# A change to a kernel

A Trainium2 kernel in raw Bass. Each change is traced through the code before it is run; then its result is given, and at the end why.

## The inputs

From the reference program:

~~~python
kernel_name = 'mk_recurrent_d1_jaxref_r8_c19768'
_drawn_inputs = setup_inputs
def setup_inputs(seed: int=0):
    np.random.seed(seed)
    _w = jnp.asarray
    def _L0_attn_setup():
        import jax, jax.numpy as jnp
        import numpy as np
        B, S, E, H = (2, 256, 256, 16)
        NOPE, ROPE, VD = (128, 64, 128)
        QH = NOPE + ROPE
        LORA = 64
        ROPE_THETA = 10000.0
        EPS = 1e-06
        def _rope(xp, cos, sin):
            d2 = xp.shape[-1] // 2
            x1, x2 = (xp[..., :d2], xp[..., d2:])
            return jnp.concatenate([x1 * cos - x2 * sin, x2 * cos + x1 * sin], axis=-1)
        key = jax.random.key(seed)
        ks = jax.random.split(key, 5)
        sd = lambda n: 1.0 / np.sqrt(n)
        return {'x': jax.random.normal(ks[0], (B, S, E), jnp.float32), 'wq': jax.random.normal(ks[1], (E, H * QH), jnp.float32) * sd(E), 'wkv_a': jax.random.normal(ks[2], (E, LORA + ROPE), jnp.float32) * sd(E), 'wkv_b': jax.random.normal(ks[3], (LORA, H * (NOPE + VD)), jnp.float32) * sd(LORA), 'wo': jax.random.normal(ks[4], (H * VD, E), jnp.float32) * sd(H * VD), 'kv_norm_scale': jnp.ones((LORA,), jnp.float32)}
    _L0_attn_in = _L0_attn_setup()
    def _L0_ffn_setup():
        import jax, jax.numpy as jnp
        import numpy as np
        HIDDEN = 256
        INTER = 704
        B, S = (2, 256)
        def _ternary(key, shape):
            return jax.random.randint(key, shape, -1, 2).astype(jnp.float32)
        key = jax.random.key(seed)
        ks = jax.random.split(key, 7)
        x = jax.random.normal(ks[0], (B, S, HIDDEN), dtype=jnp.float32)
        gate_w = _ternary(ks[1], (INTER, HIDDEN))
        up_w = _ternary(ks[2], (INTER, HIDDEN))
        down_w = _ternary(ks[3], (HIDDEN, INTER))
        gate_s = jax.random.uniform(ks[4], (INTER,), minval=0.01, maxval=0.1, dtype=jnp.float32)
        up_s = jax.random.uniform(ks[5], (INTER,), minval=0.01, maxval=0.1, dtype=jnp.float32)
        down_s = jax.random.uniform(ks[6], (HIDDEN,), minval=0.01, maxval=0.1, dtype=jnp.float32)
        return {'x': x, 'gate_w': gate_w, 'up_w': up_w, 'down_w': down_w, 'gate_s': gate_s, 'up_s': up_s, 'down_s': down_s}
    _L0_ffn_in = _L0_ffn_setup()
    _d = {'L0_attn_x': _L0_attn_in['x'], 'L0_attn_wq': _L0_attn_in['wq'], 'L0_attn_wkv_a': _L0_attn_in['wkv_a'], 'L0_attn_wkv_b': _L0_attn_in['wkv_b'], 'L0_attn_wo': _L0_attn_in['wo'], 'L0_attn_kv_norm_scale': _L0_attn_in['kv_norm_scale'], 'L0_ffn_gate_w': _L0_ffn_in['gate_w'], 'L0_ffn_up_w': _L0_ffn_in['up_w'], 'L0_ffn_down_w': _L0_ffn_in['down_w'], 'L0_ffn_gate_s': _L0_ffn_in['gate_s'], 'L0_ffn_up_s': _L0_ffn_in['up_s'], 'L0_ffn_down_s': _L0_ffn_in['down_s']}
    _x0 = _d['L0_attn_x']
    _d['L0_attn_x'] = jax.random.normal(jax.random.fold_in(jax.random.key(seed), 1), (1, 2048, 256), dtype=_x0.dtype)
    del _x0
    return _d
def setup_inputs(seed=0):
    import zlib
    import numpy as np
    out = dict(_drawn_inputs(seed))
    spreads = {'L0_attn_kv_norm_scale': (1.0, 0.6)}
    factors = {'L0_ffn_up_s': 2.809}
    for name, (base, spread) in spreads.items():
        noise = np.random.default_rng([zlib.crc32(name.encode()), seed]).standard_normal(out[name].shape)
        drawn = base * np.exp(spread * noise) if base else spread * noise
        out[name] = jnp.asarray(drawn.astype(out[name].dtype))
    for name, factor in factors.items():
        out[name] = (out[name] * factor).astype(out[name].dtype)
    return out
~~~

## The kernel

This version passes the check below. Parts that the changes do not touch are left out, as marked.

~~~python
from contextlib import ExitStack
import concourse.bass as bass
import concourse.mybir as mybir
F32 = mybir.dt.float32
F32R = mybir.dt.float32r
F16 = mybir.dt.float16
BF16 = mybir.dt.bfloat16
ALU = mybir.AluOpType
ACT = mybir.ActivationFunctionType
AX = mybir.AxisListType
P = 128
S, E = 2048, 256
H, NOPE, ROPE, VD, LORA = 16, 128, 64, 128, 64
INTER = 704
EPS_LN, EPS_RMS = 1e-5, 1e-6
SCALE = float((NOPE + ROPE) ** -0.5)
MASKED = -3.0e38
NT = S // P
KE = E // P
BANK = 512
BLK = BANK // P
NG = NT // BLK
PAIRS = H // 2
QW = 2 * (NOPE + ROPE)
KVW = 2 * (NOPE + VD)
IT = -(-INTER // P)
SBANKS = 5
VW = 2 * LORA + 1
HALF = NT // 2
LAG = 2
PU = 2 * HALF
NU = PAIRS * PU
# ... lines 33 to 45 stand in the diff
def banks(u, m):
    n1 = -(-width(u, 1) // BANK)
    return (range(0, 2), range(2, 2 + n1), range(2 + n1, SBANKS))[m]
SPLIT, BY_ACT, BY_DVE = "split", "act", "dve"
# ... lines 50 to 61 left out
    def after(self, kind, name):
        return self.counts[self.at[name]][kind]
class Steps:
    def __init__(self, names):
        self.names = names
        self.index = {n: i + 1 for i, n in enumerate(names)}
# ... lines 68 to 106 stand in the diff
        else:
            jobs += [(name, pair + 1) for name in JOBS_NEXT.get(k, ())]
# ... lines 109 to 122 left out
def after(kind, name):
    return slots_of(name).after(kind, name)
GROUP_ORDER = (3, 0, 2, 1)
def rope(g):
    return [f"rope{g}.{i}" for i in range(3)]
def side(h, g):
    return [f"{h}{g}hi", f"{h}{g}lo"]
POOL_KEY = [[f"rms{n}"] + [f"kr{n}.{i}" for i in range(6)] for n in range(NG)]
# ... lines 131 to 163 stand in the diff
def group_no(g, pair):
    return NG * pair + GROUP_ORDER.index(g)
def scores_through(u, m=2):
    return 3 * u + m + 1
# ... lines 168 to 174 stand in the diff
        def sem(name):
            return ctx.enter_context(nc.semaphore(name))
        def sb(name, shape, dt=F32, where=ctx):
            return where.enter_context(nc.sbuf_tensor(name, shape, dt))
        xT_hi = sb("xT_hi", [P, KE, S], F32R)
        xT_lo = sb("xT_lo", [P, KE, S], F32R)
        acc = sb("acc", [P, NT, E])
        ident = sb("ident", [P, P])
# ... lines 183 to 205 stand in the diff
        wkva_sb = ub("wkva_sb", [P, KE, P])
# ... lines 207 to 213 stand in the diff
        sq = ub("sq", [P, BLK, LORA])
        krope_c = ub("krope_c", [P, NT, ROPE])
        krope_s = ub("krope_s", [P, NT, ROPE])
        krot = ub("krot", [P, NT, ROPE])
# ... lines 218 to 221 left out
        rstd = ub("rstd", [P, NT])
# ... lines 223 to 227 left out
        prob12 = ab("prob12", [P, 2, W12])
        hl0 = ab("hl0", [P, 2, 2 * W0], F16)
# ... lines 230 to 244 stand in the diff
        mask = ab("mask", [P, P], BF16)
        identb = ab("identb", [P, P], BF16)
# ... lines 247 to 253 left out
        up_raw = fb("up_raw", [P, 2, IT, E])
# ... lines 255 to 269 left out
        s_ps = ctx.enter_context(nc.psum_tensor("s_ps", [P, SBANKS, BANK], F32))
# ... lines 271 to 277 stand in the diff
        pool_done = sem("pool_done")
        dve_setup = sem("dve_setup")
# ... lines 280 to 286 stand in the diff
        turned0, turned12 = [[sem(f"turned{m}_even"), sem(f"turned{m}_odd")] for m in ("0", "12")]
        pv_done, recip_done, norm_done = sem("pv_done"), sem("recip_done"), sem("norm_done")
        ffn_loaded = sem("ffn_loaded")
# ... lines 290 to 295 left out
        def f32(ap):
            return ap.bitcast(F32)
# ... lines 298 to 300 left out
        def slot_bank(name):
            if name in SETUP.at:
                return setup_bank(SETUP.at[name])
            return slot_ps[:, MAIN.at[name] % 2, :]
# ... lines 305 to 322 left out
        def _(sp):
# ... lines 324 to 333 left out
            def load_ffn():
# ... lines 335 to 340 left out
                for w, src in enumerate((gate_s, up_s)):
                    with nc.allow_non_contiguous_dma(reason="scales, one value to a partition"):
                        sp.dma_start(up_scale[:, w, 0:whole], src[0:whole * P].rearrange("(t p) -> p t", p=P)).then_inc(ffn_loaded, 16)
                        sp.dma_start(up_scale[0:rest, w, whole:whole + 1], src[whole * P:INTER].rearrange("(p o) -> p o", o=1)).then_inc(ffn_loaded, 16)
# ... lines 345 to 364 stand in the diff
            def turn_first(u):
                sp.wait_ge(pool_done, POOL.after(("low", u)))
# ... lines 367 to 369 left out
            def turn_rest(u):
                sp.wait_ge(lo_dve, 2 * u + 2)
                if u >= 2:
                    sp.wait_ge(pv_done, scores_through(u - 2, 2))
# ... lines 374 to 401 stand in the diff
            yv = out[0].rearrange("(t p) d -> p t d", p=P)
            for u in range(2 * NG):
                sp.wait_ge(y_done, u + 1)
# ... lines 405 to 408 left out
        def _(pe_eng):
# ... lines 410 to 421 left out
            def exact(out_ap, parts):
                n = 3 * len(parts)
                i = 0
                for a_hi, a_lo, b_hi, b_lo in parts:
                    for a, b in ((a_hi, b_hi), (a_hi, b_lo), (a_lo, b_hi)):
                        last = nc.tensor.matmul(out_ap, a, b, start=(i == 0), stop=(i == n - 1))
                        i += 1
                return last
            def x_tile(t):
                return [(xT_hi[:, k, t * P:(t + 1) * P], xT_lo[:, k, t * P:(t + 1) * P]) for k in range(KE)]
            def prep_job(name, pair):
# ... lines 433 to 439 left out
                elif name == "wkvT":
                    pe_eng.wait_ge(pool_done, POOL.after(("wkvs", pair)))
                    for i in range(4):
                        last = nc.tensor.transpose(ps[:, i * P:(i + 1) * P], wkvs[:, i * P:(i + 1) * P], ident[:])
# ... lines 444 to 464 stand in the diff
                if name == "wvo":
                    pe_eng.wait_ge(wo_loaded, 16 * (pair + 1))
                    for h in range(2):
                        last = nc.tensor.matmul(ps[:, 0:E], wvT[:, pair % 2, h, :], wo_sb[:, h, :], start=(h == 0), stop=(h == 1))
                    last.then_inc(slot_ready, 1)
# ... lines 470 to 478 stand in the diff
                    for i, j in enumerate((2 * half + 1, 2 * half)):
                        c = slice(j * P, (j + 1) * P)
                        last = exact(ps[:, i * E:(i + 1) * E], [(oT_hi[:, c], oT_lo[:, c], wvo_hi[:], wvo_lo[:])])
# ... lines 482 to 496 left out
            def job(name):
                if name in FFN_PREP:
                    ffn_job(name)
                elif name[0].startswith("out") or name[0] == "wvo":
                    out_job(*name)
# ... lines 502 to 526 stand in the diff
                mm.then_inc(scores_ready, 1)
# ... lines 528 to 541 left out
            def setup_job(name):
# ... lines 543 to 549 left out
                elif name[0] == "kv":
                    pe_eng.wait_ge(wkva_done, 2)
                    pe_eng.wait_ge(dve_freed, after("dve", ("xT", n, KE - 1)))
# ... lines 553 to 563 stand in the diff
                nc.tensor.transpose(o_ps[:, 0:P], ident[:], ident[:])
# ... lines 565 to 619 left out
        def _(act):
            def copy(dst, src):
                return nc.scalar.activation(dst, src, ACT.Copy)
            def slot_of(name):
                act.wait_ge(slot_ready, after("ready", name))
                return slot_bank(name)
            def prep_job(name, pair):
# ... lines 627 to 629 left out
                elif name == "wkvT":
                    blocks = ps.rearrange("p (h v c) -> p h v c", h=2, v=2)
                    copy(wkT[:], blocks[:, :, 0, 0:LORA])
# ... lines 633 to 653 stand in the diff
                elif name.startswith("outT"):
                    copy(oT_hi[:], slot_of((name, pair))).then_inc(hi_done, 1)
            def ffn_job(name):
# ... lines 657 to 663 stand in the diff
                    copy(upT_hi[:, w, k, half * c:(half + 1) * c], ps[:, 0:c]).then_inc(hi_done, 1)
# ... lines 665 to 691 left out
            for name in SETUP_ORDER:
                if name[0] == "xT":
                    _, n, k = name
                    copy(xT_hi[:, k, n * BANK:(n + 1) * BANK], slot_of(name)).then_inc(hi_done, 1)
                elif name[0] == "kv":
# ... lines 697 to 704 stand in the diff
                if u < NU:
# ... lines 706 to 742 left out
        def _(dve):
            steps = [0]
            def then_wait(instruction):
                steps[0] += 1
                instruction.then_inc(dve_setup, 1)
                dve.wait_ge(dve_setup, steps[0])
            def lo_of(name, dst, hi, cols=slice(0, BANK)):
# ... lines 750 to 762 stand in the diff
                    return
# ... lines 764 to 781 left out
            def job(name):
                if name in FFN_PREP:
                    ffn_job(name)
                elif name[0].startswith("out") or name[0] == "wvo":
# ... lines 786 to 793 stand in the diff
                dve.wait_ge(scores_ready, scores_through(u, m))
# ... lines 795 to 801 left out
            def prob_low(u, m):
                w = width(u, m)
                both = halves_of(u, m)
                dve.wait_ge(prob_hi, scores_through(u, m))
# ... lines 806 to 819 stand in the diff
                for t in range(BLK * n, BLK * n + BLK):
                    last = nc.vector.bn_stats(stat[:, t, :], acc[:, t, :])
# ... lines 822 to 842 left out
            def values_and_keys(n):
                tiles = slice(BLK * n, BLK * n + BLK)
                dve.wait_ge(pool_done, POOL.after(f"rms{n}"))
                then_wait(nc.vector.tensor_tensor(kn[:, tiles, :], kraw[:, tiles, 0:LORA],
# ... lines 847 to 864 stand in the diff
            normalise_x(1)
            dve.wait_ge(consts_loaded, 64)
# ... lines 867 to 881 left out
            squares(2)
# ... lines 883 to 897 stand in the diff
                if u >= LAG + 1:
# ... lines 899 to 902 left out
                if u <= NU:
# ... lines 904 to 909 stand in the diff
                    row_max(u + 1, 2)
            def finish(u):
                tiles = slice(2 * u, 2 * u + 2)
# ... lines 913 to 933 left out
        def _(pool):
            def run(name, issue, *waits):
                value = POOL.after(name)
                if value > 1:
                    pool.wait_ge(pool_done, value - 1)
                for s, n in waits:
                    pool.wait_ge(s, n)
                issue().then_inc(pool_done, 1)
            def tt(dst, a, b, op):
                return lambda: nc.gpsimd.tensor_tensor(dst, a, b, op)
            def memset(ap, value):
                return lambda: nc.gpsimd.memset(ap, value)
# ... lines 946 to 956 stand in the diff
            def rope_step(name, pair):
                g, i = int(name[4]), int(name[6])
                n = group_no(g, pair)
# ... lines 960 to 981 stand in the diff
                elif name == "up_scale_zero":
                    run(name, memset(up_scale[:], 0.0))
                elif name == "down_zero":
                    run(name, memset(down_raw[:, :, INTER:IT * P], 0.0))
                elif name == "down_scaled":
# ... lines 987 to 1015 left out
            def key_scale(n):
                c = slice(BLK * n, BLK * n + BLK)
                run(f"rms{n}", tt(rms[:, c], ms_eps[:, c], minus_half[:], ALU.pow), (ms_ready, n + 1))
            def rotate_key(n):
# ... lines 1020 to 1026 stand in the diff
            run("ident", lambda: nc.gpsimd.affine_select(out=ident[:], in_=ident[:], compare_op=ALU.not_equal, fill=1.0,
                                                         base=0, pattern=[[-1, P]], channel_multiplier=1))
# ... lines 1029 to 1043 left out
            rotate_key(1)
            for name in rope(3):
                rope_step(name, 0)
            key_scale(2)
            rotate_key(2)
            for name in rope(0):
# ... lines 1050 to 1055 stand in the diff
                    step(name)
            for j in range(NG * IT):
# ... lines 1058 to 1083 left out
        args.append(nc.dram_tensor(name, (P, S), F32, kind="ExternalInput").ap())
# ... lines 1085 to 1088 left out
~~~

## The check

Each version is built for the chip and then run in the instruction-level simulator with its race detector on. The run must end, and the outputs must be finite and agree with the reference within bounds. A version can fail by a data race, a semaphore race, a deadlock, NaN or inf, wrong values, a read of memory that it has not written, or a refusal by the build. The simulator fills memory that was never written with NaN and refuses most reads of bytes that still belong to an earlier tile. The race detector takes semaphore waits and drains, with what follows from them, as order. Queue order serves between TensorE's matmuls and transposes, except in the row-tile case below; on another engine it does not order a compute instruction's write after an earlier compute instruction's read, whatever the distance. It also counts as data races, when nothing orders them, two engines on one PSUM bank and 32-partition quadrant, reads included; two matmuls from different row tiles of one tiling mode into one bank and quadrant; and two Pool instructions in which different Q7 cores both read or both write the same 16 partitions, the cores being counted from each operand's start partition. A wait on an engine's compute instruction covers its earlier compute instructions. Most reads of SBUF or PSUM bytes last written under another tensor's name are refused, padding included.

## Change 1, to the kernel above

~~~diff
--- before.py
+++ after.py
@@ -33,13 +33,15 @@
 W0 = HALF * P
 W12 = (HALF + 1) * P
 TILE_ORDER = [t for k in range(HALF) for t in (NT - 1 - k, k)]
+def step_of(u):
+    return u % PU // 2
 def tile_of(u, m):
-    k = u % HALF
+    k = step_of(u)
     return k if m == 2 else NT - 1 - k
 def head_of(u):
-    return u // HALF % 2
+    return u % 2
 def width(u, m):
-    k = u % HALF
+    k = step_of(u)
     return (W0, (HALF - k) * P, (k + 1) * P)[m]
 def first_key(m):
     return W0 if m == 1 else 0
@@ -68,39 +70,32 @@
     def after(self, name):
         return self.index[name]
 SETUP_ORDER = [("xT", 0, 0), ("xT", 0, 1), ("xT", 1, 0), ("xT", 1, 1), ("kv", 0), ("wqT", 0), ("xT", 2, 0), ("xT", 2, 1), ("kv", 1),
-               ("wkvT", 0), ("xT", 3, 0), ("xT", 3, 1), ("pe3", 0), ("kv", 2), ("wabs", 0), ("kv", 3), ("K", 0, "B"), ("K", 0, "A"),
-               ("pe0", 0), ("lat3", 0), ("K", 1, "B"), ("K", 1, "A"), ("lat0", 0), ("K", 2, "B"), ("K", 2, "A"),
-               ("K", 3, "B"), ("K", 3, "A")]
+               ("wkvT", 0), ("xT", 3, 0), ("xT", 3, 1), ("kv", 2), ("wabs", 0), ("kv", 3), ("qA3", 0), ("qB3", 0), ("K", 0), ("K", 1),
+               ("qA0", 0), ("K", 2), ("qB0", 0), ("K", 3)]
 WARM_UP = 44
 SETUP_BANKS = 6
 KIND = {"wqT": BY_ACT, "wkvT": BY_ACT, "wabs": SPLIT, "wvo": SPLIT, "xT": SPLIT, "K": SPLIT, "kv": BY_ACT}
-KIND.update({f"pe{g}": BY_ACT for g in range(NG)})
-KIND.update({f"lat{g}": SPLIT for g in range(NG)})
+KIND.update({f"q{h}{g}": SPLIT for h in "AB" for g in range(NG)})
 KIND.update({f"outT{q}": SPLIT for q in range(NG)})
 KIND.update({f"outP{q}{h}": BY_DVE for q in range(NG) for h in "ab"})
 FFN_UP = [("up", w, k, half) for w in range(2) for k in range(KE) for half in range(2)]
 FFN_DOWN = [("down", i) for i in range(IT // 2)]
 FFN_PREP = FFN_UP + FFN_DOWN
 KIND.update({"up": SPLIT, "down": SPLIT})
-JOBS_BEFORE = {0: ["outP0a", "outP0b"], 1: ["outT1"], 3: ["outP1a", "outP1b"], 4: ["outT2"], 6: ["outP2a", "outP2b"],
-               7: ["outT3"], 9: ["outP3a"], 10: ["outP3b"]}
-JOBS_OWN = {10: ["wvo"], 14: ["outT0"]}
-JOBS_NEXT = {2: ["wqT"], 5: ["pe3"], 7: ["wkvT"], 8: ["pe0"], 9: ["wabs"], 11: ["pe2", "lat3"], 12: ["lat0"], 13: ["pe1"],
-             14: ["lat2"], 15: ["lat1"]}
-JOBS_FIRST = {-1: ["pe2"], 0: ["pe1", "lat2"], 1: ["lat1"]}
-JOBS_OWN_LAST = {10: ["wvo"], 12: ["outT0"], 14: ["outP0a", "outP0b"]}
-FFN_COUNT = {7: 1, 8: 2, 9: 1, 11: 2, 12: 1, 13: 2, 15: 2}
-OUT_LAST = [(name, PAIRS - 1) for name in ("outT1", "outP1a", "outP1b", "outT2", "outP2a", "outP2b", "outT3", "outP3a", "outP3b")]
+JOBS_BEFORE = {2: ["outT3"], 4: ["outP3a", "outP3b"]}
+JOBS_OWN = {0: ["qA2"], 1: ["qB2"], 2: ["qA1"], 3: ["qB1"], 5: ["wvo"], 6: ["outT0"], 7: ["outP0a", "outP0b"], 10: ["outT1"],
+            12: ["outP1a", "outP1b"], 14: ["outT2"], 15: ["outP2a", "outP2b"]}
+JOBS_NEXT = {3: ["wqT"], 5: ["wkvT"], 6: ["wabs"], 8: ["qA3"], 9: ["qB3"], 10: ["qA0"], 11: ["qB0"]}
+FFN_COUNT = {8: 1, 9: 2, 10: 1, 11: 2, 13: 2, 14: 1, 15: 2}
+OUT_LAST = [(name, PAIRS - 1) for name in ("outP2a", "outP2b", "outT3", "outP3a", "outP3b")]
 def jobs_at(u):
     pair, k = divmod(u, PU)
     jobs = []
-    if u in JOBS_FIRST:
-        jobs += [(name, 0) for name in JOBS_FIRST[u]]
     if 0 <= u < NU:
         last = pair == PAIRS - 1
         if pair > 0:
             jobs += [(name, pair - 1) for name in JOBS_BEFORE.get(k, ())]
-        jobs += [(name, pair) for name in (JOBS_OWN_LAST if last else JOBS_OWN).get(k, ())]
+        jobs += [(name, pair) for name in JOBS_OWN.get(k, ()) if (name, pair) not in OUT_LAST]
         if last:
             done = sum(n for i, n in FFN_COUNT.items() if i < k)
             jobs += FFN_PREP[done:done + FFN_COUNT.get(k, 0)]
@@ -131,33 +126,22 @@
 POOL_W = ["wpe_hi", "wpe_lo", "wkvs"]
 POOL_SETUP = ["half", "ones", "ident0", "ident", "wkvs0", "wvT0", "v1", "identb", "mask0", "mask"] + [
     f"rstd{n}" for n in range(NG)] + [(w, 0) for w in POOL_W] + POOL_KEY[0] + POOL_KEY[1] + [(r, 0) for r in rope(3)] + POOL_KEY[2] + [
-    (r, 0) for r in rope(0)] + POOL_KEY[3]
-POOL_NEXT = {2: ["wpe_hi"], 3: ["wpe_lo"], 4: ["wkvs"], 7: rope(3)[:2], 8: [rope(3)[2], "A3hi"], 9: ["A3lo"], 10: rope(0)[:2],
-             11: [rope(0)[2], "A0hi"], 12: ["A0lo", "B3hi"], 13: ["B3lo", rope(2)[0]], 14: rope(2)[1:], 15: side("A", 2) + ["B0hi"]}
-POOL_OWN = {0: ["B0lo", rope(1)[0]], 1: rope(1)[1:], 2: side("A", 1), 3: side("B", 2), 4: side("B", 1)}
-POOL_FIRST = {0: side("B", 3) + side("B", 0), 1: rope(2), 2: side("A", 2) + rope(1)[:1], 3: rope(1)[1:] + side("A", 1),
-              5: side("B", 2), 6: side("B", 1)}
-POOL_NEXT_FIRST = {4: POOL_W}
-POOL_OWN_LAST = {0: ["B0lo", rope(1)[0]], 1: rope(1)[1:], 2: side("A", 1), 3: side("B", 2), 4: side("B", 1)}
-POOL_FFN = {4: ["up_zero", "up_scale_zero", "down_zero"], 6: ["up_scaled0"], 7: ["up_scaled1"], 8: ["down_scaled"]}
+    (r, 0) for r in rope(0)] + POOL_KEY[3] + [(r, 0) for r in side("B", 3) + side("B", 0)]
+POOL_NEXT = {1: ["wkvs"], 6: ["wpe_hi"], 7: ["wpe_lo"], 10: rope(3)[:1], 11: rope(3)[1:] + ["A3hi"], 12: ["A3lo", rope(0)[0], "B3hi"],
+             13: ["B3lo"] + rope(0)[1:], 14: side("A", 0), 15: side("B", 0)}
+POOL_OWN = {2: rope(2)[:1], 3: rope(2)[1:] + ["A2hi"], 4: ["A2lo", rope(1)[0], "B2hi"], 5: ["B2lo"] + rope(1)[1:], 6: side("A", 1),
+            7: side("B", 1)}
+POOL_FFN = {6: ["up_zero", "up_scale_zero", "down_zero"], 8: ["up_scaled0", "up_scaled1"], 9: ["down_scaled"]}
+ROPE_B_OWN, ROPE_B_NEXT = {4: 2, 6: 1}, {12: 3, 14: 0}
 def steps_at(u):
     pair, k = divmod(u, PU)
     last = pair == PAIRS - 1
-    own = POOL_FIRST if pair == 0 else POOL_OWN_LAST if last else POOL_OWN
-    steps = [(name, pair) for name in own.get(k, ())]
+    steps = [(name, pair) for name in POOL_OWN.get(k, ())]
     if last:
         steps += POOL_FFN.get(k, [])
     else:
-        late = {**{i: n for i, n in POOL_NEXT.items() if i > 4}, **POOL_NEXT_FIRST} if pair == 0 else POOL_NEXT
-        steps += [(name, pair + 1) for name in late.get(k, ())]
+        steps += [(name, pair + 1) for name in POOL_NEXT.get(k, ())]
     return steps
-TABLES_AT = {}
-for u in range(NU):
-    for name in steps_at(u):
-        if not isinstance(name, str) and name[0].startswith("rope") and name[0].endswith(".1"):
-            n = NG * name[1] + GROUP_ORDER.index(int(name[0][4])) + 1
-            if n < NG * PAIRS:
-                TABLES_AT[u + 1] = GROUP_ORDER[n % NG], n // NG
 POOL = Steps(POOL_SETUP + [name for u in range(NU) for name in [("low", u)] + steps_at(u)])
 def query_cols(g):
     return slice(g * BANK, (g + 1) * BANK)
@@ -168,7 +152,7 @@
 def queries_free(head, g, pair):
     if pair == 0:
         return 0
-    return scores_through((pair - 1) * PU + head * HALF + (HALF // 2 if g in (3, 0) else HALF) - 1)
+    return scores_through((pair - 1) * PU + (PU // 2 if g in (3, 0) else PU) - 2 + head)
 def mla_gated_ffn_kernel(nc, x, wq, wkv_a, wkv_b, wo, kv_scale, gate_w, up_w, down_w, gate_s, up_s,
                          down_s, cos_in, sin_in, cosT_in, sinT_in, out):
     with ExitStack() as ctx:
@@ -183,23 +167,29 @@
         attn = ExitStack()
         def ab(name, shape, dt=F32):
             return sb(name, shape, dt, attn)
-        cosT = ab("cosT", [P, BANK])
-        sinT = ab("sinT", [P, BANK])
+        cosT = ab("cosT", [P, S])
+        sinT = ab("sinT", [P, S])
         q_pe = ab("q_pe", [P, BANK])
         q_swap = ab("q_swap", [P, BANK])
         pe = ab("pe", [P, 2, BANK])
+        pe_b = ab("pe_b", [LORA, 2, BANK])
         wq_sb = ab("wq_sb", [P, KE, QW])
-        wpe_hi = ab("wpe_hi", [P, KE, 2, ROPE], F32R)
-        wpe_lo = ab("wpe_lo", [P, KE, 2, ROPE], F32R)
+        wc_hi = ab("wc_hi", [P, KE, 2, P], F32R)
+        wc_lo = ab("wc_lo", [P, KE, 2, P], F32R)
         wqT = ab("wqT", [P, 2, KE, P])
         wkvs = ab("wkvs", [P, KVW])
         wkT = ab("wkT", [P, 2, LORA])
-        QA_hi, QA_lo = ab("QA_hi", [P, S], F32R), ab("QA_lo", [P, S], F32R)
-        KA_hi, KA_lo = ab("KA_hi", [P, S], F32R), ab("KA_lo", [P, S], F32R)
-        KB_hi, KB_lo = ab("KB_hi", [P, S], F32R), ab("KB_lo", [P, S], F32R)
-        QB_hi, QB_lo = ab("QB_hi", [P, S], F32R), ab("QB_lo", [P, S], F32R)
-        Q_hi, Q_lo = [QA_hi, QB_hi], [QA_lo, QB_lo]
-        K_hi, K_lo = [KA_hi, KB_hi], [KA_lo, KB_lo]
+        wvT = ab("wvT", [P, 2, 2, P])
+        wo_sb = ab("wo_sb", [P, 2, E])
+        Q_hi, Q_lo = [[None, None], [None, None]], [[None, None], [None, None]]
+        for part, groups in enumerate(("30", "21")):
+            for head in range(2):
+                Q_hi[head][part] = ab(f"Q{'AB'[head]}{groups}_hi", [P, 2, BANK], F32R)
+                Q_lo[head][part] = ab(f"Q{'AB'[head]}{groups}_lo", [P, 2, BANK], F32R)
+        K_hi, K_lo = ab("K_hi", [P, S], F32R), ab("K_lo", [P, S], F32R)
+        def queries(q, head, g):
+            i = GROUP_ORDER.index(g)
+            return q[head][i // 2][:, i % 2, :]
         setup = ExitStack()
         def ub(name, shape, dt=F32):
             return sb(name, shape, dt, setup)
@@ -207,7 +197,7 @@
         wkva_hi = ub("wkva_hi", [P, KE, P], F32R)
         wkva_lo = ub("wkva_lo", [P, KE, P], F32R)
         kraw = ub("kraw", [P, NT, P])
-        kcat = ub("kcat", [P, NT, 3 * LORA])
+        kcat = ub("kcat", [P, NT, 2 * LORA])
         kn = ub("kn", [P, NT, LORA])
         cos_sb = ub("cos_sb", [P, NT, ROPE // 2])
         sin_sb = ub("sin_sb", [P, NT, ROPE // 2])
@@ -230,15 +220,11 @@
         hl12 = ab("hl12", [P, 2, 2 * W12], F16)
         pT0 = ab("pT0", [P, 2, 2 * HALF, P], F16)
         pT12 = ab("pT12", [P, 2, 2 * (HALF + 1), P], F16)
-        o_pair = ab("o_pair", [P, NT, P])
+        o_tiles = ab("o_tiles", [P, 2, BLK, P])
         oT_hi = ab("oT_hi", [P, BANK], F32R)
         oT_lo = ab("oT_lo", [P, BANK], F32R)
         v = ab("v", [P, NT, VW + 1], F16)
         ones = ab("ones", [P, 1])
-        wvT = ab("wvT", [P, 2, 2, P])
-        wo_sb = ab("wo_sb", [P, 2, E])
-        wabs_hi = ab("wabs_hi", [P, KE, P], F32R)
-        wabs_lo = ab("wabs_lo", [P, KE, P], F32R)
         wvo_hi = ab("wvo_hi", [P, E], F32R)
         wvo_lo = ab("wvo_lo", [P, E], F32R)
         scale_sb = ab("scale_sb", [LORA, 1])
@@ -271,7 +257,8 @@
         slot_ps = ctx.enter_context(nc.psum_tensor("slot_ps", [P, 2, BANK], F32))
         o_ps = ctx.enter_context(nc.psum_tensor("o_ps", [P, BANK], F32))
         x_loaded = [sem(f"x_loaded{n}") for n in range(NG)]
-        consts_loaded, tables_loaded = sem("consts_loaded"), sem("tables_loaded")
+        consts_loaded = sem("consts_loaded")
+        tables_loaded = [sem(f"tables_loaded{g}") for g in range(NG)]
         wq_loaded, wkv_loaded, wo_loaded = sem("wq_loaded"), sem("wkv_loaded"), sem("wo_loaded")
         slot_ready, hi_done = sem("slot_ready"), sem("hi_done")
         act_freed, dve_freed = sem("act_freed"), sem("dve_freed")
@@ -280,7 +267,7 @@
         xn_done, kcat_done, wkva_done = sem("xn_done"), sem("kcat_done"), sem("wkva_done")
         var_ready, ms_ready = sem("var_ready"), sem("ms_ready")
         queries_split = sem("queries_split")
-        swapped = sem("swapped")
+        swapped, rope_b = sem("swapped"), sem("rope_b")
         scores_ready, part_done, max_ready = sem("scores_ready"), sem("part_done"), sem("max_ready")
         exp_done, prob_hi = sem("exp_done"), sem("prob_hi")
         lo_dve = sem("lo_dve")
@@ -345,20 +332,17 @@
                 sp.dma_start(down_raw[:, :, 0:INTER], down_w.rearrange("(k p) i -> p k i", p=P)).then_inc(ffn_loaded, 16)
                 with nc.allow_non_contiguous_dma(reason="scales, one value to a partition"):
                     sp.dma_start(down_scale[:], down_s.rearrange("(k p) -> p k", p=P)).then_inc(ffn_loaded, 16)
-            def load_tables(g, pair):
-                n = group_no(g, pair)
-                if n >= 1:
-                    before = GROUP_ORDER[(n - 1) % NG], (n - 1) // NG
-                    sp.wait_ge(pool_done, POOL.after((f"rope{before[0]}.1", before[1])))
-                sp.dma_start(cosT[:], cosT_in[:, query_cols(g)]).then_inc(tables_loaded, 16)
-                sp.dma_start(sinT[:], sinT_in[:, query_cols(g)]).then_inc(tables_loaded, 16)
+            def load_tables(g):
+                sp.dma_start(cosT[:, query_cols(g)], cosT_in[:, query_cols(g)]).then_inc(tables_loaded[g], 16)
+                sp.dma_start(sinT[:, query_cols(g)], sinT_in[:, query_cols(g)]).then_inc(tables_loaded[g], 16)
             def swap(g, pair):
                 half = ROPE // 2
-                sp.wait_ge(act_freed, after("act", (f"pe{g}", pair)))
+                sp.wait_ge(hi_done, after("hi", (f"qB{g}", pair)))
                 n = group_no(g, pair)
                 if n >= 1:
                     before = GROUP_ORDER[(n - 1) % NG], (n - 1) // NG
                     sp.wait_ge(pool_done, POOL.after((f"rope{before[0]}.2", before[1])))
+                    sp.wait_ge(rope_b, n)
                 for i in range(4):
                     a, b = slice(i * half, (i + 1) * half), slice((i ^ 1) * half, (i ^ 1) * half + half)
                     sp.dma_start(q_swap[a, :], q_pe[b, :]).then_inc(swapped, 16)
@@ -374,28 +358,27 @@
                 sp.dma_start_transpose(pT12[:, u % 2], hl12[:, u % 2, :]).then_inc(turned12[u % 2], 16)
             load(0)
             load_wo(0)
-            load_tables(3, 0)
-            swap(3, 0)
-            load_tables(0, 0)
-            swap(0, 0)
-            load_tables(2, 0)
+            for g in GROUP_ORDER[:2]:
+                load_tables(g)
+            for g in GROUP_ORDER[:2]:
+                swap(g, 0)
+            for g in GROUP_ORDER[2:]:
+                load_tables(g)
             for u in range(NU):
                 pair, k = divmod(u, PU)
                 turn_first(u)
                 for name in jobs_at(u - 1):
-                    if name[0].startswith("pe"):
+                    if name[0].startswith("qB"):
                         swap(int(name[0][2:]), name[1])
-                if u in TABLES_AT:
-                    load_tables(*TABLES_AT[u])
                 turn_rest(u)
                 if pair < PAIRS - 1 and k == 0:
                     sp.wait_ge(slot_ready, after("ready", ("wabs", pair)))
                     sp.wait_ge(pool_done, POOL.after(("wpe_lo", pair)))
                     load(pair + 1)
-                if pair < PAIRS - 1 and k == 11:
+                if pair < PAIRS - 1 and k == 7:
                     sp.wait_ge(slot_ready, after("ready", ("wvo", pair)))
                     load_wo(pair + 1)
-                if pair == PAIRS - 1 and k == 5:
+                if pair == PAIRS - 1 and k == 6:
                     load_ffn()
             sp.wait_ge(pv_done, 3 * NU)
             sp.dma_start(x_in[:], xv).then_inc(x_again, 16)
@@ -444,21 +427,17 @@
                 elif name == "wabs":
                     pe_eng.wait_ge(act_freed, after("act", ("wkvT", pair)))
                     for k in range(KE):
-                        for h in (1, 0):
-                            c = k * P + (1 - h) * LORA
+                        for h in range(2):
+                            c = k * P + h * LORA
                             last = nc.tensor.matmul(ps[:, c:c + LORA], wqT[:, h, k, :], wkT[:, h, :], start=True, stop=True)
-                elif name.startswith("lat"):
+                else:
+                    h, g = "AB".index(name[1]), int(name[2])
                     pe_eng.wait_ge(dve_freed, after("dve", ("wabs", pair)))
-                    c = query_cols(int(name[3:]))
-                    last = exact(ps, [(wabs_hi[:, k, :], wabs_lo[:, k, :], xT_hi[:, k, c], xT_lo[:, k, c]) for k in range(KE)])
-                else:
-                    g = int(name[2:])
                     pe_eng.wait_ge(pool_done, POOL.after(("wpe_lo", pair)))
                     if pair == 0:
                         pe_eng.wait_ge(dve_freed, after("dve", ("xT", g, KE - 1)))
                     c = query_cols(g)
-                    last = exact(ps, [(wpe_hi[:, k, :, :].rearrange("p h c -> p (h c)"), wpe_lo[:, k, :, :].rearrange("p h c -> p (h c)"),
-                                       xT_hi[:, k, c], xT_lo[:, k, c]) for k in range(KE)])
+                    last = exact(ps, [(wc_hi[:, k, h, :], wc_lo[:, k, h, :], xT_hi[:, k, c], xT_lo[:, k, c]) for k in range(KE)])
                 last.then_inc(slot_ready, 1)
             def out_job(name, pair):
                 ps = slot((name, pair))
@@ -470,9 +449,9 @@
                     return
                 q = int(name[4])
                 if name.startswith("outT"):
-                    pe_eng.wait_ge(norm_done, pair * PU + HALF + 2 * q + 2)
+                    pe_eng.wait_ge(norm_done, pair * PU + 4 * q + 4)
                     for j in range(BLK):
-                        last = nc.tensor.transpose(ps[:, j * P:(j + 1) * P], o_pair[:, TILE_ORDER[4 * q + j], :], ident[:])
+                        last = nc.tensor.transpose(ps[:, j * P:(j + 1) * P], o_tiles[:, q % 2, j, :], ident[:])
                 else:
                     pe_eng.wait_ge(dve_freed, after("dve", (f"outT{q}", pair)))
                     half = "ab".index(name[5])
@@ -502,25 +481,25 @@
                 else:
                     prep_job(*name)
             def scores(u, m):
-                pair, k = divmod(u, HALF)
-                pair //= 2
+                pair, k = u // PU, step_of(u)
                 head, t, w, k0 = head_of(u), tile_of(u, m), width(u, m), first_key(m)
                 if u >= 1:
                     pe_eng.wait_ge(exp_done, scores_through(u - 1, max(i for i in range(3) if set(banks(u - 1, i)) & set(banks(u, m)))))
                 if k % (HALF // 2) == 0 and m != 1:
                     g = t // BLK
-                    pe_eng.wait_ge(dve_freed, after("dve", (f"lat{g}", pair)))
+                    pe_eng.wait_ge(dve_freed, after("dve", (f"q{'AB'[head]}{g}", pair)))
                     if pair == 0 and head == 0 and g in GROUP_ORDER[:2]:
                         pe_eng.wait_ge(queries_split, GROUP_ORDER.index(g) + 1)
                     else:
                         pe_eng.wait_ge(pool_done, POOL.after((f"{'AB'[head]}{g}lo", pair)))
-                q = slice(t * P, (t + 1) * P)
+                q = slice(t % BLK * P, (t % BLK + 1) * P)
+                q_hi, q_lo = queries(Q_hi, head, t // BLK), queries(Q_lo, head, t // BLK)
                 for i, b in enumerate(banks(u, m)):
                     c0 = i * BANK
                     c = min(BANK, w - c0)
                     ends = c0 + c == w and m > 0
-                    for j, (a, kk) in enumerate(((Q_hi, K_hi), (Q_hi, K_lo), (Q_lo, K_hi))):
-                        mm = nc.tensor.matmul(s_ps[:, b, 0:c], a[head][:, q], kk[head][:, k0 + c0:k0 + c0 + c],
+                    for j, (a, kk) in enumerate(((q_hi, K_hi), (q_hi, K_lo), (q_lo, K_hi))):
+                        mm = nc.tensor.matmul(s_ps[:, b, 0:c], a[:, q], kk[:, k0 + c0:k0 + c0 + c],
                                               start=(j == 0), stop=(j == 2 and not ends))
                     if ends:
                         mm = nc.tensor.matmul(s_ps[:, b, c - P:c], identb[:], mask[:], start=False, stop=True)
@@ -553,11 +532,10 @@
                     for j in range(BLK):
                         last = exact(ps[:, j * P:(j + 1) * P], [(*a, wkva_hi[:, k, :], wkva_lo[:, k, :]) for k, a in enumerate(x_tile(BLK * n + j))])
                 else:
-                    c = 0 if name[2] == "B" else LORA
                     pe_eng.wait_ge(kcat_done, n + 1)
                     pe_eng.wait_ge(pool_done, POOL.after(f"kr{n}.5"))
                     for j in range(BLK):
-                        last = nc.tensor.transpose(ps[:, j * P:(j + 1) * P], kcat[:, BLK * n + j, c:c + P], ident[:])
+                        last = nc.tensor.transpose(ps[:, j * P:(j + 1) * P], kcat[:, BLK * n + j, :], ident[:])
                 last.then_inc(slot_ready, 1)
             pe_eng.wait_ge(pool_done, POOL.after("ident"))
             for _ in range(WARM_UP):
@@ -633,21 +611,18 @@
                     copy(wvT[:, pair % 2, 0, 0:LORA], blocks[:, 0, 1, 0:LORA])
                     copy(wvT[:, pair % 2, 1, LORA:P], blocks[:, 1, 1, 0:LORA]).then_inc(act_freed, 1)
                 elif name == "wabs":
-                    copy(wabs_hi[:].rearrange("p k c -> p (k c)"), ps[:, 0:KE * P]).then_inc(hi_done, 1)
-                elif name.startswith("lat"):
-                    g = int(name[3:])
-                    c = query_cols(g)
-                    if pair > 0:
-                        act.wait_ge(scores_ready, queries_free(1, g, pair))
-                    copy(QA_hi[LORA:P, c], ps[LORA:P, :])
-                    copy(QB_hi[0:LORA, c], ps[0:LORA, :]).then_inc(hi_done, 1)
-                else:
-                    n = group_no(int(name[2:]), pair)
+                    copy(wc_hi[:, :, :, ROPE:P], ps[:, 0:KE * P].rearrange("p (k h c) -> p k h c", k=KE, h=2)).then_inc(hi_done, 1)
+                else:
+                    h, g = "AB".index(name[1]), int(name[2])
+                    n = group_no(g, pair)
                     if n >= 1:
                         before = GROUP_ORDER[(n - 1) % NG], (n - 1) // NG
                         act.wait_ge(swapped, 64 * n)
                         act.wait_ge(pool_done, POOL.after((f"rope{before[0]}.0", before[1])))
-                    copy(q_pe[:], ps).then_inc(act_freed, 1)
+                    copy(q_pe[h * ROPE:(h + 1) * ROPE, :], ps[0:ROPE, :])
+                    if pair > 0:
+                        act.wait_ge(scores_ready, queries_free(h, g, pair))
+                    copy(queries(Q_hi, h, g)[ROPE:P, :], ps[ROPE:P, :]).then_inc(hi_done, 1)
             def out_job(name, pair):
                 if name == "wvo":
                     copy(wvo_hi[:], slot_of((name, pair))[:, 0:E]).then_inc(hi_done, 1)
@@ -657,7 +632,7 @@
                 ps = slot_of(name)
                 if name == FFN_UP[0]:
                     act.wait_ge(pool_done, POOL.after(("B1lo", PAIRS - 1)))
-                    act.wait_ge(scores_ready, scores_through((PAIRS - 1) * PU + HALF - 1))
+                    act.wait_ge(scores_ready, scores_through((PAIRS - 1) * PU + PU // 2 - 1))
                 if name in FFN_UP:
                     _, w, k, half = name
                     c = IT // 2 * P
@@ -697,8 +672,8 @@
                     n = name[1]
                     copy(kraw[:, BLK * n:BLK * n + BLK, :].rearrange("p t c -> p (t c)"), slot_of(name)).then_inc(act_freed, 1)
                 elif name[0] == "K":
-                    _, n, which = name
-                    copy(K_hi["AB".index(which)][:, n * BANK:(n + 1) * BANK], slot_of(name)).then_inc(hi_done, 1)
+                    _, n = name
+                    copy(K_hi[:, n * BANK:(n + 1) * BANK], slot_of(name)).then_inc(hi_done, 1)
                 else:
                     prep_job(*name)
             for u in range(NU + 1):
@@ -750,13 +725,21 @@
                 dve.wait_ge(hi_done, after("hi", name))
                 nc.vector.tensor_tensor(dst, slot_bank(name)[:, cols], hi, ALU.subtract).then_inc(dve_freed, 1)
             def wabs_lo_of(name):
-                lo_of(name, wabs_lo[:].rearrange("p k c -> p (k c)"), f32(wabs_hi[:].rearrange("p k c -> p (k c)")), slice(0, KE * P))
-            def lat_lo(name):
-                c = query_cols(int(name[0][3:]))
-                ps = slot_bank(name)
                 dve.wait_ge(hi_done, after("hi", name))
-                nc.vector.tensor_tensor(QA_lo[LORA:P, c], ps[LORA:P, :], f32(QA_hi[LORA:P, c]), ALU.subtract)
-                nc.vector.tensor_tensor(QB_lo[0:LORA, c], ps[0:LORA, :], f32(QB_hi[0:LORA, c]), ALU.subtract).then_inc(dve_freed, 1)
+                nc.vector.tensor_tensor(wc_lo[:, :, :, ROPE:P], slot_bank(name)[:, 0:KE * P].rearrange("p (k h c) -> p k h c", k=KE, h=2),
+                                        f32(wc_hi[:, :, :, ROPE:P]), ALU.subtract).then_inc(dve_freed, 1)
+            def query_lo(name):
+                h, g = "AB".index(name[0][1]), int(name[0][2])
+                dve.wait_ge(hi_done, after("hi", name))
+                nc.vector.tensor_tensor(queries(Q_lo, h, g)[ROPE:P, :], slot_bank(name)[ROPE:P, :], f32(queries(Q_hi, h, g)[ROPE:P, :]),
+                                        ALU.subtract).then_inc(dve_freed, 1)
+            def rope_of_b(g, pair):
+                n = group_no(g, pair)
+                dve.wait_ge(pool_done, POOL.after((f"rope{g}.1", pair)))
+                if n >= 2:
+                    before = GROUP_ORDER[(n - 2) % NG], (n - 2) // NG
+                    dve.wait_ge(pool_done, POOL.after((f"B{before[0]}lo", before[1])))
+                nc.vector.tensor_tensor(pe_b[:, n % 2, :], pe[ROPE:P, n % 2, :], q_swap[ROPE:P, :], ALU.add).then_inc(rope_b, 1)
             def out_job(name, pair):
                 if name == "wvo":
                     lo_of((name, pair), wvo_lo[:], f32(wvo_hi[:]), slice(0, E))
@@ -786,8 +769,8 @@
                     out_job(*name)
                 elif name[0] == "wabs":
                     wabs_lo_of(name)
-                elif name[0].startswith("lat"):
-                    lat_lo(name)
+                elif name[0].startswith("q"):
+                    query_lo(name)
             def row_max(u, m):
                 src = score_bank(u, m)
                 r = (2 * u + m // 2) % 4
@@ -806,14 +789,15 @@
                 nc.vector.tensor_tensor(both[:, w:2 * w], prob_of(u, m), both[:, 0:w], ALU.subtract).then_inc(lo_dve, 1)
             def normalise(u):
                 pair, k = divmod(u, PU)
-                head, high, low = head_of(u), tile_of(u, 0), tile_of(u, 2)
+                head = head_of(u)
                 o = o_ps[:, 0:2 * (LORA + 1)].rearrange("p (t c) -> p t c", t=2)
                 dve.wait_ge(pv_done, scores_through(u))
                 nc.vector.reciprocal(rinv[:, u % 2, :], o[:, :, LORA]).then_inc(recip_done, 1)
                 dve.wait_ge(recip_done, u + 1)
-                if pair > 0 and k < HALF and k % 2 == 0:
-                    dve.wait_ge(slot_ready, after("ready", (f"outT{k // 2}", pair - 1)))
-                nc.vector.tensor_tensor(o_pair[:, high:(low - 1 if low else None):low - high, head * LORA:(head + 1) * LORA],
+                q, j = divmod(k // 2, 2)
+                if k % 4 == 0 and (q >= 2 or pair > 0):
+                    dve.wait_ge(slot_ready, after("ready", (f"outT{(q - 2) % NG}", pair - (q < 2))))
+                nc.vector.tensor_tensor(o_tiles[:, q % 2, 2 * j:2 * j + 2, head * LORA:(head + 1) * LORA],
                                         o[:, :, 0:LORA], rinv[:, u % 2, :].unsqueeze(2).to_broadcast([P, 2, LORA]), ALU.mult).then_inc(norm_done, 1)
             def stats(n):
                 dve.wait_ge(x_loaded[n], 16)
@@ -847,18 +831,16 @@
                                                   rms[:, tiles].unsqueeze(2).to_broadcast([P, BLK, LORA]), ALU.mult))
                 then_wait(nc.vector.tensor_copy(v[:, tiles, 0:LORA], kn[:, tiles, :]))
                 nc.vector.tensor_tensor(v[:, tiles, LORA + 1:VW], kn[:, tiles, :], v[:, tiles, 0:LORA], ALU.subtract)
-                nc.vector.tensor_scalar(kcat[:, tiles, 0:LORA], kn[:, tiles, :], SCALE, None, ALU.mult)
-                nc.vector.tensor_scalar(kcat[:, tiles, 2 * LORA:3 * LORA], kn[:, tiles, :], SCALE, None, ALU.mult).then_inc(kcat_done, 1)
+                nc.vector.tensor_scalar(kcat[:, tiles, ROPE:P], kn[:, tiles, :], SCALE, None, ALU.mult).then_inc(kcat_done, 1)
             def keys_lo(n):
                 c = slice(n * BANK, (n + 1) * BANK)
-                for i, which in ((1, "B"), (0, "A")):
-                    lo_of(("K", n, which), K_lo[i][:, c], f32(K_hi[i][:, c]))
+                lo_of(("K", n), K_lo[:, c], f32(K_hi[:, c]))
             def split_first(g):
-                c = query_cols(g)
-                src = pe[0:LORA, group_no(g, 0) % 2, :]
+                src = pe[0:ROPE, group_no(g, 0) % 2, :]
+                hi, lo = queries(Q_hi, 0, g)[0:ROPE, :], queries(Q_lo, 0, g)[0:ROPE, :]
                 dve.wait_ge(pool_done, POOL.after((f"rope{g}.2", 0)))
-                then_wait(nc.vector.tensor_copy(QA_hi[0:LORA, c], src))
-                nc.vector.tensor_tensor(QA_lo[0:LORA, c], src, f32(QA_hi[0:LORA, c]), ALU.subtract).then_inc(queries_split, 1)
+                then_wait(nc.vector.tensor_copy(hi, src))
+                nc.vector.tensor_tensor(lo, src, f32(hi), ALU.subtract).then_inc(queries_split, 1)
             stats(0)
             stats(1)
             normalise_x(0)
@@ -883,15 +865,19 @@
             wabs_lo_of(("wabs", 0))
             squares(3)
             nc.vector.memset(acc[:, 0:NT // 2, :], 0.0)
+            query_lo(("qA3", 0))
+            query_lo(("qB3", 0))
             keys_lo(0)
             values_and_keys(2)
             nc.vector.memset(acc[:, NT // 2:NT, :], 0.0)
-            lat_lo(("lat3", 0))
             keys_lo(1)
             values_and_keys(3)
-            lat_lo(("lat0", 0))
+            query_lo(("qA0", 0))
+            rope_of_b(3, 0)
             split_first(3)
             keys_lo(2)
+            query_lo(("qB0", 0))
+            rope_of_b(0, 0)
             split_first(0)
             keys_lo(3)
             for u in range(-1, NU + LAG + 1):
@@ -904,6 +890,11 @@
                     for name in jobs_at(u - 1):
                         job(name)
                 if 0 <= u < NU:
+                    pair, k = divmod(u, PU)
+                    if k in ROPE_B_OWN:
+                        rope_of_b(ROPE_B_OWN[k], pair)
+                    if k in ROPE_B_NEXT and pair < PAIRS - 1:
+                        rope_of_b(ROPE_B_NEXT[k], pair + 1)
                     prob_low(u, 1)
                     prob_low(u, 2)
                 if u + 1 < NU:
@@ -946,11 +937,11 @@
             def weight_step(name, pair):
                 pew = wq_sb[:].rearrange("p k (h c) -> p k h c", h=2)[:, :, :, NOPE:NOPE + ROPE]
                 if name == "wpe_hi":
-                    free = ((slot_ready, after("ready", ("pe1", pair - 1))),) if pair > 0 else ()
-                    run((name, pair), tt(wpe_hi[:], pew, ones[:].unsqueeze(2).unsqueeze(3).to_broadcast([P, KE, 2, ROPE]), ALU.mult),
+                    free = ((slot_ready, after("ready", ("qB1", pair - 1))),) if pair > 0 else ()
+                    run((name, pair), tt(wc_hi[:, :, :, 0:ROPE], pew, ones[:].unsqueeze(2).unsqueeze(3).to_broadcast([P, KE, 2, ROPE]), ALU.mult),
                         (wq_loaded, 16 * (pair + 1)), *free)
                 elif name == "wpe_lo":
-                    run((name, pair), tt(wpe_lo[:], pew, wpe_hi[:].bitcast(F32), ALU.subtract))
+                    run((name, pair), tt(wc_lo[:, :, :, 0:ROPE], pew, wc_hi[:, :, :, 0:ROPE].bitcast(F32), ALU.subtract))
                 else:
                     run((name, pair), tt(wkvs[0:LORA, :], wkvs[0:LORA, :], scale_sb[:].to_broadcast([LORA, KVW]), ALU.mult),
                         (wkv_loaded, 16 * (pair + 1)), (consts_loaded, 64))
@@ -960,22 +951,23 @@
                 turned = pe[:, n % 2, :]
                 if i == 0:
                     done = ((queries_split, n - 1),) if 2 <= n < 4 else ()
-                    run((name, pair), tt(turned, q_pe[:], cosT[:], ALU.mult), (act_freed, after("act", (f"pe{g}", pair))),
-                        (tables_loaded, 32 * (n + 1)), *done)
+                    run((name, pair), tt(turned, q_pe[:], cosT[:, query_cols(g)], ALU.mult), (hi_done, after("hi", (f"qB{g}", pair))),
+                        (tables_loaded[g], 32), *done)
                 elif i == 1:
-                    run((name, pair), tt(q_swap[:], q_swap[:], sinT[:], ALU.mult), (swapped, 64 * (n + 1)))
-                else:
-                    run((name, pair), tt(turned, turned, q_swap[:], ALU.add))
+                    run((name, pair), tt(q_swap[:], q_swap[:], sinT[:, query_cols(g)], ALU.mult), (swapped, 64 * (n + 1)))
+                else:
+                    run((name, pair), tt(turned[0:ROPE, :], turned[0:ROPE, :], q_swap[0:ROPE, :], ALU.add))
             def split_step(name, pair):
                 head, g = "AB".index(name[0]), int(name[1])
-                rows = slice(head * LORA, (head + 1) * LORA)
-                c = query_cols(g)
-                src = pe[rows, group_no(g, pair) % 2, :]
+                n = group_no(g, pair)
+                src = (pe_b if head else pe)[0:ROPE, n % 2, :]
+                hi, lo = queries(Q_hi, head, g)[0:ROPE, :], queries(Q_lo, head, g)[0:ROPE, :]
                 if name.endswith("hi"):
                     free = ((scores_ready, queries_free(head, g, pair)),) if pair > 0 else ()
-                    run((name, pair), tt(Q_hi[head][rows, c], src, ones[rows, :].to_broadcast([LORA, BANK]), ALU.mult), *free)
-                else:
-                    run((name, pair), tt(Q_lo[head][rows, c], src, Q_hi[head][rows, c].bitcast(F32), ALU.subtract))
+                    added = ((rope_b, n + 1),) if head else ()
+                    run((name, pair), tt(hi, src, ones[0:ROPE, :].to_broadcast([ROPE, BANK]), ALU.mult), *free, *added)
+                else:
+                    run((name, pair), tt(lo, src, hi.bitcast(F32), ALU.subtract))
             def ffn_step(name):
                 if name == "up_zero":
                     run(name, memset(up_raw[:, :, IT - 1, :], 0.0))
@@ -1020,7 +1012,7 @@
                 c = slice(BLK * n, BLK * n + BLK)
                 rotate(lambda i: f"kr{n}.{i}", kraw[:, c, LORA:P], krot[:, c, :], krope_c[:, c, :], krope_s[:, c, :], n,
                        (act_freed, after("act", ("kv", n))), (consts_loaded, 64))
-                run(f"kr{n}.5", lambda: nc.gpsimd.tensor_scalar(kcat[:, c, LORA:2 * LORA], krot[:, c, :], SCALE, 1.0, ALU.mult, ALU.mult))
+                run(f"kr{n}.5", lambda: nc.gpsimd.tensor_scalar(kcat[:, c, 0:ROPE], krot[:, c, :], SCALE, 1.0, ALU.mult, ALU.mult))
             run("half", memset(minus_half[:], -0.5))
             run("ones", memset(ones[:], 1.0))
             run("ident0", memset(ident[:], 0.0))
@@ -1050,6 +1042,9 @@
                 rope_step(name, 0)
             key_scale(3)
             rotate_key(3)
+            for g in GROUP_ORDER[:2]:
+                for name in side("B", g):
+                    split_step(name, 0)
             for u in range(NU):
                 prob_low(u)
                 for name in steps_at(u):
~~~

### Trace

1. The hunks, in diff order.
   - Head: `step_of`; `head_of(u) = u % 2`, so heads alternate inside a pair.
   - Job tables: `SETUP_ORDER` loses the two K variants and takes `qA/qB` jobs. `KIND`, `JOBS_*`, `FFN_COUNT` and `OUT_LAST` are redrawn.
   - Pool tables: `POOL_SETUP` gains the B splits at its end; `ROPE_B_OWN` and `ROPE_B_NEXT` are new; `TABLES_AT` goes.
   - `queries_free` follows the interleaved heads.
   - Buffers: full `cosT`/`sinT` [P, S], new `pe_b`, merged `wc_hi/lo`, queries in four-way parts, one `K_hi/K_lo`, `kcat` 128 wide, `o_tiles` in place of `o_pair`, `wvT`/`wo_sb` moved.
   - Semaphores: `tables_loaded[g]`, new `rope_b`.
   - SP: `load_tables` without waits; `swap` waits on `hi_done` and `rope_b`.
   - PE: query jobs over `wc`; `outT` from `o_tiles`; scores over one K.
   - ACT: query copies to `q_pe` halves and Q rows 64..127.
   - DVE: `query_lo`, `rope_of_b`, `normalise`, `keys_lo`, the setup sequence and the loop.
   - Pool: `wc` writes, rope steps, splits on rows 0..63, `kr*.5`, B splits after `rotate_key(3)`.

2. Layout of the contraction. `kcat[:, c, 0:ROPE]` is rotated keys and `kcat[:, tiles, ROPE:P]` is `kn * SCALE`, so K rows are rope 0..63 and latent 64..127. `wc` columns are 0:64 from `pew` and 64:128 from `wabs`. `wabs` writes PSUM column `k * P + h * LORA`, which the copy's `(k h c)` pattern reads back. The contraction is consistent.

3. Operands. `rope_of_b` reads `pe[ROPE:P]` and `q_swap[ROPE:P]`, both starting at partition 64. The Trainium skill's Vector page warns about two SBUF inputs that start in different quadrants; here they share one. The Pool splits start at partition 0 in every operand, so Q7 cores stay on their own 16 partitions. `query_lo` has one PSUM input and one SBUF input, within the PSUM page's limit of one PSUM tensor input.

4. `q_pe`, `q_swap`, `pe`. ACT waits `swapped, 64 * n` and `rope{before}.0` before writing `q_pe`, which covers both readers. `swap` for group number n waits for the previous `rope.2` and `rope_b >= n`, which covers Pool's and DVE's reads of `q_swap`. Does rope.0 of n+2 overwrite `pe[64:128]` before `rope_of_b` of n has read it? Pool's rope.1 of n+1 needs `swapped >= 64 * (n + 2)`, and that swap was held on `rope_b >= n + 1`. Rope.1 of n+1 comes earlier in Pool's chain, so the write is ordered.

5. That new wait makes SP depend on DVE during setup, so the setup order needs a trace. `GROUP_ORDER = (3, 0, 2, 1)` gives group 3 n = 0 and group 0 n = 1. SP issues `swap(3, 0)`, then `swap(0, 0)`. The latter executes `sp.wait_ge(rope_b, n)` with n = 1.

6. Who raises `rope_b` to 1? Only `rope_of_b` increments it: `... ALU.add).then_inc(rope_b, 1)` on DVE. Its first call is `rope_of_b(3, 0)`. The new DVE sequence is `keys_lo(0)`, `values_and_keys(2)`, memset, `keys_lo(1)`, `values_and_keys(3)`, `query_lo(("qA0", 0))`, `rope_of_b(3, 0)`. The increment therefore lies behind `values_and_keys(3)`.

7. What does `values_and_keys(3)` wait on? Its first wait is `dve.wait_ge(pool_done, POOL.after(f"rms{n}"))`, n = 3. `POOL_KEY[3]` begins with `rms3`. `POOL_SETUP` ends with `rope(3)`, `POOL_KEY[2]`, `rope(0)`, `POOL_KEY[3]`, then the B sides. The issue code agrees: `rope_step` for `rope(3)`, `key_scale(2)`, `rotate_key(2)`, `rope_step` for `rope(0)`, `key_scale(3)`. Each `run` adds 1 to `pool_done` and waits for `value - 1`, so `rms3` cannot count before `rope0.0`, `rope0.1` and `rope0.2`.

8. What do those three wait on? `rope0.0` waits `hi_done` of `qB0`. `SETUP_ORDER` has K2 before `qB0`; K2 needs `kcat_done` 3 from `values_and_keys(2)` and `kr2.5`, both reachable. The slot of `qB0` (index 21) reuses that of index 15, `qA3`, freed early on DVE. ACT's `qA0` needs `swapped` 64 and `rope3.0`, also reachable. So `rope0.0` can run.
   `rope0.1` waits `(swapped, 64 * (n + 1))`, n = 1, so 128. `swap(3, 0)` gives 4 × 16 = 64. The other 64 can come only from `swap(0, 0)`.

9. The cycle:
   - DVE stands at `values_and_keys(3)`, waiting for `rms3` on `pool_done`.
   - Pool stands at `rope0.1`, waiting for `swapped >= 128`.
   - SP stands in `swap(0, 0)`, waiting for `rope_b >= 1`.
   - `rope_b` 1 comes from DVE's `rope_of_b(3, 0)`, behind its present wait.

   Could another increment break it? `swapped` is raised only by `swap`; the other swaps are in SP's main loop, after this one. `pool_done` is a chain. DVE's waits sit in its own instruction stream, and a later instruction cannot pass them. In the version before, `swap(0, 0)` waited only on ACT's `pe0` copy and Pool's `rope3.2`, neither of which depends on `values_and_keys(3)`, so the loop was not closed there.

10. Remaining places, briefly.
    - Main loop: `rope_of_b(2, pair)` at k = 4 needs `rope2.1`, issued by Pool at k = 3; its swap is at SP k = 2, after `qB2` at k = 1. No similar loop shows in the printed lines.
    - `o_tiles`: with q % 2 buffers, `normalise` at k % 4 == 0 waits for the `outT` two groups earlier, wrapping into the previous pair.
    - `wc_hi` rope columns: `wpe_hi` waits for `slot_ready` of the previous pair's `qB1`. The latent columns are copied only after the next `wabs` is ready, which PE issues after `qB1`.
    - FFN overlay: at the last pair's k = 6, Pool's memsets precede B1hi, so they are not ordered against `rope_of_b(1)`. Whether their bytes meet `q_swap` depends on allocations left out, so no finding rests on it.

11. Weighing. The setup cycle of step 9 needs no particular timing: each of the three waits is unconditional and every schedule reaches it before the first score step. The possible FFN overlap lies at the last pair and would never be reached. The forecast is that setup stops, with DVE, Pool and SP each waiting for the next.

Verdict before the run: it deadlocks (chance of passing: 3 in 100).

### Result

The version deadlocked.

~~~text
DeadlockException: Deadlock detected!
simulate(): machine quiescent with 26 timeline(s) still parked — deadlock:
  core 0 I-13270: parked on SemWait { wait: SyncWait { sync_type: semaphore, id: 112, ant_name: Some("slot_ready"), wait_mode: sem_ge_imm, wait_value: Some(23), wait_reg: None }, receive_overhead_ns: 8 }
  core 0 I-1404: parked on SemWait { wait: SyncWait { sync_type: semaphore, id: 119, ant_name: Some("kcat_done"), wait_mode: sem_ge_imm, wait_value: Some(4), wait_reg: None }, receive_overhead_ns: 12 }
  core 0 I-16380: parked on SemWait { wait: SyncWait { sync_type: semaphore, id: 116, ant_name: Some("pool_done"), wait_mode: sem_ge_imm, wait_value: Some(45), wait_reg: None }, receive_overhead_ns: 7 }
[cut]
~~~

## Trying a fix

Step 9 found this cycle. In the message, `pool_done` 45 is `rms3`, DVE's wait in `values_and_keys(3)`; `kcat_done` 4 and `slot_ready` 23 are PE and ACT behind it at K3. The repair tried here is to raise `rope_b` to 1 before that wait.

~~~diff
--- before.py
+++ after.py
@@ -871,8 +871,8 @@
             values_and_keys(2)
             nc.vector.memset(acc[:, NT // 2:NT, :], 0.0)
+            rope_of_b(3, 0)
             keys_lo(1)
             values_and_keys(3)
             query_lo(("qA0", 0))
-            rope_of_b(3, 0)
             split_first(3)
             keys_lo(2)
~~~

`rope_of_b(3, 0)` needs `rope3.1`, which Pool finishes before `rms2`, already awaited by `values_and_keys(2)`. `swap(0, 0)` can then feed `rope0.1`, and `rms3` follows. The `dve_freed` and `rope_b` orders are unchanged, and no buffer grows. The main risk is a fault the deadlock hid, chiefly the FFN memsets at the last pair's k = 6 against DVE's reads of `q_swap`; that layout is not printed. Chance of passing: 72 in 100.

The patched version failed with a data race.

~~~text
RaceCondition: Single-core race (core 0)
WRITE(up_scale) without proper synchronization with prior op READ(q_swap) which is DVE instruction #1243, but this WRITE is only synchronized with DVE instructions through #1231.
Prior Instruction I-18734 : DVE TensorTensor wait:S[pool_done]>=384 out=[dt.float32@pe_b_set+512:[[1024, 64], [1, 512]]] in=[dt.float32@pe_set+66048:[[1024, 64], [1, 512]], dt.float32@q_swap_set+32768:[[512, 64], [1, 512]]] op=AluOpType.add  update:S[rope_b]++1
Current Instruction I-20211 :  PL Memset wait:S[pool_done]>=404 out=[dt.float32@up_scale_set:[[12, 128], [1, 12]]] mode=Const constant=0  update:S[pool_done]++1
~~~

### A second try, on top of the first

The run shows the deadlock gone and a fault it hid: the race that step 10 left open. Pool's `up_scale_zero` memset, waiting for `pool_done` 404, writes `up_scale` over bytes of `q_swap`. DVE instruction #1243 is the last pair's `rope_of_b(1)`: it awaits `pool_done` 384, writes `pe_b` and raises `rope_b`; the memset is ordered only after DVE's #1231. Pool issues the memsets at k = 6, before B1hi, the next Pool step to wait on `rope_b`. Change 1 moved q_swap's rows 64 to 127 to a DVE reader without giving them that wait. Group 1 of pair 7 has n = 31, so the count is 32, `NG * PAIRS`. On `up_zero` the wait covers all three memsets; SP's `load_ffn` already follows `turn_rest(6)`, whose `lo_dve` 2u + 2 comes after this read.

~~~diff
--- before.py
+++ after.py
@@ -971,5 +971,5 @@
             def ffn_step(name):
                 if name == "up_zero":
-                    run(name, memset(up_raw[:, :, IT - 1, :], 0.0))
+                    run(name, memset(up_raw[:, :, IT - 1, :], 0.0), (rope_b, NG * PAIRS))
                 elif name == "up_scale_zero":
                     run(name, memset(up_scale[:], 0.0))
~~~

`rope_b` 32 comes from exactly the DVE read named, so the memsets follow it. No cycle shows: that add needs `rope1.1`, issued by Pool at k = 5, and `B0lo` from the previous pair's k = 15. Pool has also issued `low` for k = 6 before it waits. The remaining risk is another FFN buffer over attention storage still in use, such as the queries read until the last scores; that layout is left out. Chance of passing: 83 in 100.

The patched version passed the check.

The run confirms the two hunks together under the check; the patched version was not run on a chip. The race run had already shown the first hunk, alone, ending the deadlock. The patch cures both faults: one add is issued earlier, and the memsets wait for the read that they would overwrite. It gives up the overlap of `up_zero` with that read. The race run reported only `up_scale_zero`, so the wait might stand there instead; that was not run, and the layout that would settle it is left out.

## Why change 1 failed

The rule for the deadlock comes from the code: a semaphore wait ends only if the increment it needs does not lie behind another wait that itself depends on the first. A chip would hang too (not run): the Trainium skill's Debugging Trainium Hangs page names unsatisfiable semaphore waits as a cause.

The rule for the race is the check's: a write over bytes that another engine reads must be ordered after that read, even where the bytes now belong to another tensor. Before the change Pool itself did the whole `rope{g}.2` add, so its own `pool_done` chain put the memsets after every compute read of `q_swap`. That chain alone does not order the memsets after the last pair's read on DVE; that takes a wait on `rope_b`, or on an increment that follows the read, as `lo_dve` does for SP's `load_ffn`.

The trace in hindsight. Steps 5 to 9 decided the result and hold.

Step 10 left open the last pair's memsets against `rope_of_b(1, pair)`, because the allocations are left out. The race run settles it: the bytes of `up_scale` and `q_swap` do meet, and the order was missing. Step 11 rightly expected setup to stop before that place, so only a version without the deadlock could show it.

To carry over. When part of a computation moves to another engine and a buffer-reuse wait is added for it, place the new increment in that engine's issue order and follow every wait ahead of it, setup included, back to the waiter. Then look for every later writer of the bytes that the moved part reads, under other tensor names too, and see that it is ordered after the new reader, by a wait of its own where the waits already there do not do it.
